# A change to a kernel

A Trainium2 kernel in raw Bass. Each change is traced through the code before it is run; then its result is given, and at the end why.

## The inputs

From the reference program:

~~~python
kernel_name = 'mk_xattn_ffn_d1_seqx_r8_2b48e6'
~~~

The reference program's inputs, by name, type and shape:

~~~text
x: float32 [4, 256, 256]
itok_BxS_13_99985: int32 [4, 256]
ctx_2048: float32 [4, 256, 256]
L0_ffn_gate_w: float32 [8, 256]
L0_ffn_expert_fc1: float32 [8, 176, 256]
L0_ffn_expert_fc2: float32 [8, 176, 256]
L0_ffn_expert_proj: float32 [8, 256, 176]
L0_ffn_shared_fc1: float32 [704, 256]
L0_ffn_shared_fc2: float32 [704, 256]
L0_ffn_shared_proj: float32 [256, 704]
L0_ffn_shared_gate_w: float32 [1, 256]
~~~

## The kernel

This version passes the check below. Parts that the changes do not touch are left out, as marked.

~~~python
from contextlib import ExitStack
import concourse.bass as bass
from concourse import mybir
ALU = mybir.AluOpType
ACT = mybir.ActivationFunctionType
AX = mybir.AxisListType
F32 = mybir.dt.float32
F32R = mybir.dt.float32r
BF16 = mybir.dt.bfloat16
I32 = mybir.dt.int32
U32 = mybir.dt.uint32
P = 128
D = 256
KD = D // P
TOK = 1024
NT = TOK // P
HALF = 512
TH = HALF // P
E1 = 4
F1 = 256
VOCAB = 12500
E2 = 8
F2 = 176
FS = 704
NJ1 = E1 * F1 // P
NJS = -(-FS // P)
WT = 3 * D
NB = F2 // 2
WU = KD * 2 * F2
WD = 2 * D
WX = WU + WD
NX = 2 * TOK // P + E2 - 1
ROW = D + 2
OOB = 4096.0
GW = 16
NG = 10
EPS = 1e-5
LAG = 2
NSTAGE = 2
CH = 4
LOADS = [(c, min(CH, NX - c)) for c in range(0, NX, CH)]
def schedule():
    h1 = [("u1", 0, j) for j in range(NJ1)], [("u1", 1, j) for j in range(NJ1)]
    sh = [("us", 0, j) for j in range(NJS)], [("us", 1, j) for j in range(NJS)]
    return ([("t", 0, 0), ("t", 1, 0)] + h1[0] + h1[1][:6] + [("t", 0, 0)] + h1[1][6:]
            + sh[0][:3] + [("t", 1, 0), ("r", 0, 0)] + sh[0][3:] + [("p", 0, 0)] + sh[1])
STEPS = schedule()
UNITS = [i for i, s in enumerate(STEPS) if s[0][0] == "u"]
T_STEPS = [i for i, s in enumerate(STEPS) if s[0] == "t"]
LAST_OF_GROUP = {"u1": NJ1 - 1, "us": NJS - 1}
def ends_group(u):
    kind, _, j = STEPS[UNITS[u]]
    return j == LAST_OF_GROUP[kind]
GROUP_END = [u for u in range(len(UNITS)) if ends_group(u)]
NORM_STEP = {2: UNITS[GROUP_END[0]] + LAG + 1, 3: UNITS[GROUP_END[1]] + LAG + 1}
def downs_after(i):
    n = len(STEPS)
    if i < n - 1:
        return [u for u, s in enumerate(UNITS) if s + LAG == i]
    return [u for u, s in enumerate(UNITS) if s + LAG >= i]
def group_of(u):
    return sum(ends_group(v) for v in range(u))
def first_of_group(u):
    return STEPS[UNITS[u]][2] == 0
def units_until(i):
    return sum(s < i for s in UNITS)
def t_index(i):
    return sum(s[0] == "t" for s in STEPS[:i])
def program(nc, x, ids, ctx_t, ws, wx, gate, out):
    with ExitStack() as ctx:
        def sb(name, shape, dt):
            return ctx.enter_context(nc.sbuf_tensor(name, shape, dt))
        def sem(name):
            return ctx.enter_context(nc.semaphore(name))
        w_hi = sb("w_hi", [P, E2 * WX], F32R)
        w_lo = sb("w_lo", [P, E2 * WX], F32R)
        W1 = E1 * KD * F1
# ... lines 78 to 83 left out
        g_lo = sb("g_lo", [P, KD, NG], F32R)
        stage = sb("stage", [P, NSTAGE, WX], F32)
        xs = sb("xs", [P, NT, D], F32)
        xn = sb("xn", [P, NT, ROW], F32)
        xt_hi = sb("xt_hi", [P, KD, TOK], F32R)
        xt_lo = sb("xt_lo", [P, KD, TOK], F32R)
        eid = sb("eid", [P, HALF], BF16)
        mask = sb("mask", [P, E1, TOK], BF16)
        work = sb("work", [P, 6, HALF], F32)
        PAIRS = work[:].rearrange("p (q t) c -> p q t c", q=3)
        sg = work[:, 0:2]
        sm = work[:, 2:4]
        hf = work[:, 4:6]
        idb = [work[:, h].bitcast(I32) for h in range(2)]
        h_hi = sb("h_hi", [P, 3, HALF], F32R)
        h_lo = sb("h_lo", [P, 3, HALF], F32R)
        xr = sb("xr", [P, 2, CH, ROW], F32)
        xp_hi, xp_lo = [a[:, :, 0:D].rearrange("p r (k n) -> p r k n", k=KD) for a in (h_hi, h_lo)]
        hp_hi, hp_lo = [a[0:NB, :, D:2 * D].rearrange("p r (b n) -> p r b n", b=2) for a in (h_hi, h_lo)]
        sp_ = sb("sp_", [P, 2, F2], F32)
# ... lines 104 to 122 left out
        gs = sb("gs", [P, NT], F32)
# ... lines 124 to 143 left out
        te2 = sb("te2", [P, NX], F32)
        te_i = sb("te_i", [P, NX], I32)
        row = sb("row", [P, NX], I32)
        slot = [[ctx.enter_context(nc.psum_tensor(f"slot{i}_{b}", [P, HALF], F32)) for b in range(3)]
                for i in range(2)]
        yb = [ctx.enter_context(nc.psum_tensor(f"y{b}", [P, 2, D], F32)) for b in range(TH // 2)]
        rows_in = nc.dram_tensor("rows_in", (NX * P, ROW), F32).ap()
        rows_out = nc.dram_tensor("rows_out", (2 * TOK, D), F32).ap()
        x_in = [sem(f"x_in{h}") for h in range(2)]
        g_in = sem("g_in")
        ids_in = [sem(f"ids_in{h}") for h in range(2)]
        stage_in = [sem(f"stage_in{i}") for i in range(NSTAGE)]
        consts = sem("consts")
        fill_ok = sem("fill_ok")
        filled = sem("filled")
        lo_pool = sem("lo_pool")
        lo_dve = sem("lo_dve")
        whi_ok = sem("whi_ok")
        ghi_ok = sem("ghi_ok")
        g_ok = sem("g_ok")
        ids_used = sem("ids_used")
        mask_ok = sem("mask_ok")
        ve_ok = sem("ve_ok")
        rstd_ok = sem("rstd_ok")
        nmr_ok = sem("nmr_ok")
        xn_ok = sem("xn_ok")
        z_ok = sem("z_ok")
        drained = sem("drained")
        thi_ok = sem("thi_ok")
        silu_ok = sem("silu_ok")
        sm_ok = sem("sm_ok")
        hhi_ok = sem("hhi_ok")
        hlo_ok = sem("hlo_ok")
        down_ok = sem("down_ok")
        y_free = sem("y_free")
        lg_ok = sem("lg_ok")
        exp_ok = sem("exp_ok")
# ... lines 181 to 199 left out
        chain = sem("chain")
        out_ok = sem("out_ok")
        stored = sem("stored")
        xf = x.rearrange("(t p) d -> p t d", p=P)
        of = out.rearrange("(t p) d -> p t d", p=P)
        NSTG = E1 + NJS + E2
        NPOOL = E1 + NJS + 4
        def stage_views(n):
            raw = stage[:, n % NSTAGE]
            if n < E1:
                raw = raw[:, 0:KD * F1].rearrange("p (k f) -> p k f", k=KD)
                return ctx_t[:, n], raw, w1_hi[:, n], w1_lo[:, n]
            if n < E1 + NJS:
                j = n - E1
                return ws[j], raw[:, 0:WT], ws_hi[:, j], ws_lo[:, j]
            e = n - E1 - NJS
            return wx[e], raw, wx_hi[:, e], wx_lo[:, e]
        def pair_buf(q):
            return PAIRS[:, q % 3]
        def split_done(eng, n):
            if n < NPOOL:
                eng.wait_ge(lo_pool, n + 1)
            else:
                eng.wait_ge(lo_dve, n - NPOOL + 1)
        block = ctx.enter_context(nc.Block())
        @block.sync
        def _(sp):
            for h in range(2):
                sp.dma_start(xs[:, TH * h:TH * h + TH], xf[:, TH * h:TH * h + TH]).then_inc(x_in[h], 16)
            for h in range(2):
                sp.dma_start(idb[h], ids[h * HALF:(h + 1) * HALF].partition_broadcast(P)).then_inc(ids_in[h], 16)
            for n in range(NSTG):
                if n >= NSTAGE:
                    split_done(sp, n - NSTAGE)
                src, dst, _, _ = stage_views(n)
                sp.dma_start(dst, src).then_inc(stage_in[n % NSTAGE], 16)
                if n == 1:
                    sp.dma_start(g_raw[:], gate).then_inc(g_in, 16)
                if n == 3:
                    sp.wait_ge(fill_ok, 2)
                    sp.dma_start(rows_in.rearrange("(j p) c -> p j c", p=P),
                                 fill[:].unsqueeze(1).broadcast_to([P, NX, ROW])).then_inc(filled, 16)
            sp.wait_ge(sent, 16 * 2 * NT)
            for c, (j0, nj) in enumerate(LOADS):
                if c >= 2:
                    sp.wait_ge(xt_ok, LOADS[c - 1][0])
                    sp.wait_ge(row_ok, LOADS[c - 1][0])
                sp.dma_start(xr[:, c % 2, 0:nj], rows_in.rearrange("(j p) c -> p j c", p=P)[:, j0:j0 + nj])\
                    .then_inc(rows_ok[c % 2], 16)
            for i in range(3):
                sp.wait_ge(back[i], 16 * len(range(i, NX, 3)))
            pairs = rows_out.rearrange("(t p k) d -> p t (k d)", p=P, k=2)
            for q in range(NT // 2):
                if q >= 3:
                    sp.wait_ge(out_ok, 2 * (q - 2))
                sp.dma_start(pair_buf(q), pairs[:, 2 * q:2 * q + 2]).then_inc(pair_in[q % 3], 16)
            for q in range(NT // 2):
                sp.wait_ge(out_ok, 2 * q + 2)
                sp.dma_start(of[:, 2 * q:2 * q + 2], xs[:, 2 * q:2 * q + 2]).then_inc(stored, 16)
            sp.wait_ge(stored, 16 * NT // 2)
        @block.gpsimd
        def _(pool):
# ... lines 262 to 266 left out
            nc.gpsimd.memset(fill[:, 0:D], 0.0).then_inc(fill_ok, 1)
            nc.gpsimd.memset(fill[:, D:ROW], OOB).then_inc(fill_ok, 1)
            nc.gpsimd.iota(iota8[:], pattern=[[1, E2]], base=0, channel_multiplier=0,
                           allow_small_or_imprecise_dtypes=True)
            nc.gpsimd.iota(iota_j[:], pattern=[[1, NX], [0, E2]], base=0, channel_multiplier=0,
                           allow_small_or_imprecise_dtypes=True)
            nc.gpsimd.iota(xn[:, :, D], pattern=[[2 * P, NT]], base=0, channel_multiplier=2,
                           allow_small_or_imprecise_dtypes=True).then_inc(consts, 1)
            pool.wait_ge(consts, 1)
            nc.gpsimd.affine_select(out=ident[:], in_=ident[:], compare_op=ALU.not_equal, fill=1.0,
                                    base=0, pattern=[[-1, P]], channel_multiplier=1)
            nc.gpsimd.affine_select(out=upper[:], in_=upper[:], compare_op=ALU.is_gt, fill=0.0, base=0,
                                    pattern=[[1, P]], channel_multiplier=-1).then_inc(consts, 1)
            def rstds(n):
                t = TH * (n % 2)
                pool.wait_ge(ve_ok, n + 1)
                nc.gpsimd.tensor_tensor(rstd[:, t:t + TH], ve[:, t:t + TH], half_neg[:],
                                        ALU.pow).then_inc(rstd_ok, 1)
            def split_lo(n):
                _, raw, hi, lo = stage_views(n)
                pool.wait_ge(whi_ok, n + 1)
                nc.gpsimd.tensor_tensor(lo, raw, hi.bitcast(F32), ALU.subtract).then_inc(lo_pool, 1)
            rstds(0)
            rstds(1)
            done = 0
            for _ in range(2):
                split_lo(done)
                done += 1
            n_norm = 2
            u = 0
            for i, (kind, h, j) in enumerate(STEPS):
                if kind == "u1":
                    pool.wait_ge(silu_ok, u + 1)
                    pool.wait_ge(mask_ok, h + 1)
                    if u >= 2:
                        pool.wait_ge(drained, UNITS[u - 2] + 1)
                    nc.gpsimd.tensor_tensor(sm[:, u % 2], sg[:, u % 2],
                                            mask[:, j * P // F1, h * HALF:(h + 1) * HALF],
                                            ALU.mult).then_inc(sm_ok, 1)
                    u += 1
                if done < NPOOL and kind == "u1":
                    split_lo(done)
                    done += 1
                if kind == "u1" and h == 1 and j == 2:
                    rstds(2)
                if kind == "us" and h == 0 and j == 1:
                    rstds(3)
            pool.wait_ge(place_ok, 1)
            pool.wait_ge(filled, 16)
            for t in range(NT):
                for k in range(2):
                    nc.gpsimd.indirect_dma_start(
                        out=rows_in, out_offset=bass.IndirectOffsetOnAxis(ap=place[:, k, t:t + 1].bitcast(U32), axis=0),
                        in_=xn[:, t], in_offset=None).then_inc(sent, 16)
            for j in range(NX):
                pool.wait_ge(yp_ok, j + 1)
                pool.wait_ge(row_ok, j + 1)
                nc.gpsimd.indirect_dma_start(
                    out=rows_out, out_offset=bass.IndirectOffsetOnAxis(ap=row[:, j:j + 1].bitcast(U32), axis=0),
                    in_=yp[:, j % 3], in_offset=None, bounds_check=2 * TOK - 1, oob_is_err=False)\
                    .then_inc(back[j % 3], 16)
        @block.scalar
        def _(act):
            def split_hi(n):
                _, raw, hi, _ = stage_views(n)
                if n == E1 + NJS + 6:
                    act.wait_ge(down_ok, 2 * NJ1)
                act.wait_ge(stage_in[n % NSTAGE], 16 * (n // NSTAGE + 1))
                nc.scalar.copy(hi, raw).then_inc(whi_ok, 1)
            def normalize(n):
                act.wait_ge(nmr_ok, n + 1)
                if n >= 2:
                    act.wait_ge(z_ok, T_STEPS[n - 2] + 1)
                for t in range(TH):
                    g = TH * (n % 2) + t
                    nc.scalar.activation(xn[:, g, 0:D], xs[:, g], ACT.Identity, bias=nmr[:, g:g + 1],
                                         scale=rstd[:, g:g + 1]).then_inc(xn_ok, 1)
# ... lines 344 to 348 left out
            def split_h(v):
                act.wait_ge(drained, UNITS[v] + 1)
                if v >= 3:
                    act.wait_ge(down_ok, v - 2)
                nc.scalar.copy(h_hi[:, v % 3], hf[:, v % 2]).then_inc(hhi_ok, 1)
            for i, (kind, h, j) in enumerate(STEPS):
                s = slot[i % 2]
                act.wait_ge(z_ok, i + 1)
                if kind == "t":
                    n = t_index(i)
                    cols = slice(h * HALF, (h + 1) * HALF)
                    for k in range(KD):
                        nc.scalar.copy(xt_hi[:, k, cols], s[k][:]).then_inc(thi_ok, 1)
                    if n == 0:
                        normalize(1)
                        split_hi(1)
                        done = 2
                elif kind == "r":
                    act.wait_ge(lg_ok, 1)
                    nc.scalar.activation(ee[:], lg[:], ACT.Exp).then_inc(exp_ok, 1)
                    nc.scalar.activation(eg[:], s[0][:, 0:NT * GW].rearrange("p (t g) -> p t g", g=GW)[:, :, E2],
                                         ACT.Exp, scale=-1.0).then_inc(exp_ok, 1)
                elif kind == "p":
                    pass
                else:
                    if u == 0:
                        act.wait_ge(mask_ok, 2)
                    if u >= 2:
                        act.wait_ge(drained, UNITS[u - 2] + 1)
                    nc.scalar.activation(sg[:, u % 2], s[0][:], ACT.Silu).then_inc(silu_ok, 1)
                    pending.append(u)
                    u += 1
                if len(pending) > 1 or (pending and kind in "trp"):
                    split_h(pending.pop(0))
                if done < NSTG and (kind == "u1" and done < NPOOL + 2 or kind == "us" and j % 2 and h + j > 1):
                    split_hi(done)
                    done += 1
                if i == NORM_STEP[2]:
                    normalize(2)
                if i == NORM_STEP[3]:
                    normalize(3)
                if i == 1:
                    act.wait_ge(g_in, 16)
                    nc.scalar.copy(g_hi[:], g_raw[:]).then_inc(ghi_ok, 1)
            for v in pending:
                split_h(v)
# ... lines 395 to 397 left out
            def rows_hi(j):
                act.wait_ge(xt_ok, j + 1)
                if j >= 3:
                    act.wait_ge(up_ok, j - 2)
                nc.scalar.copy(xp_hi[:, j % 3], slot[j % 2][0][:, 0:D].rearrange("p (k n) -> p k n", k=KD))\
                    .then_inc(xhi_ok, 1)
            def gate_silu(j):
                act.wait_ge(up_ok, j + 1)
                if j >= 2:
                    act.wait_ge(hp_ok, j - 1)
                nc.scalar.activation(sp_[:, j % 2], slot[j % 2][1][:, 0:F2], ACT.Silu).then_inc(sp_ok, 1)
            def hidden_hi(j):
                act.wait_ge(ht_ok, j + 1)
                if j >= 3:
                    act.wait_ge(yd_ok, j - 2)
                nc.scalar.copy(hp_hi[:, j % 3], slot[j % 2][2][0:NB, 0:D].rearrange("p (b n) -> p b n", b=2))\
                    .then_inc(hphi_ok, 1)
# ... lines 415 to 425 left out
        def _(dve):
            links = [0]
            def link(ins):
                links[0] += 1
                ins.then_inc(chain, 1)
                dve.wait_ge(chain, links[0])
            def statistics(n):
                t0 = TH * (n % 2)
                if n < 2:
                    dve.wait_ge(x_in[n], 16)
                for t in range(t0, t0 + TH):
                    last = nc.vector.bn_stats(st[:, t], xs[:, t])
                link(last)
                for t in range(t0, t0 + TH):
                    last = nc.vector.bn_aggr(mv[:, t], st[:, t])
                link(last)
                nc.vector.tensor_scalar(ve[:, t0:t0 + TH], mv[:, t0:t0 + TH, 1], EPS, None,
                                        ALU.add).then_inc(ve_ok, 1)
                dve.wait_ge(rstd_ok, n + 1)
                nc.vector.scalar_tensor_tensor(nmr[:, t0:t0 + TH], mv[:, t0:t0 + TH, 0], -1.0,
                                               rstd[:, t0:t0 + TH], ALU.mult, ALU.mult).then_inc(nmr_ok, 1)
            def masks(h):
                cols = slice(h * HALF, (h + 1) * HALF)
                dve.wait_ge(ids_in[h], 16)
                if h:
                    dve.wait_ge(mask_ok, 1)
                link(nc.vector.tensor_scalar(eid[:], idb[h], float(VOCAB // E1), None, ALU.is_ge))
                link(nc.vector.scalar_tensor_tensor(eid[:], idb[h], float(2 * (VOCAB // E1)), eid[:],
                                                    ALU.is_ge, ALU.add))
                nc.vector.scalar_tensor_tensor(eid[:], idb[h], float(3 * (VOCAB // E1)), eid[:],
                                               ALU.is_ge, ALU.add).then_inc(ids_used, 1)
                dve.wait_ge(ids_used, h + 1)
                for e in range(E1):
                    last = nc.vector.tensor_scalar(mask[:, e, cols], eid[:], float(e), None, ALU.is_equal)
                last.then_inc(mask_ok, 1)
            def split_h(v):
                dve.wait_ge(hhi_ok, v + 1)
                nc.vector.tensor_tensor(h_lo[:, v % 3], hf[:, v % 2], h_hi[:, v % 3].bitcast(F32),
                                        ALU.subtract).then_inc(hlo_ok, 1)
            def split_lo(n):
                _, raw, hi, lo = stage_views(n)
                dve.wait_ge(whi_ok, n + 1)
                nc.vector.tensor_tensor(lo, raw, hi.bitcast(F32), ALU.subtract).then_inc(lo_dve, 1)
            def drain_y(g, h):
                dve.wait_ge(down_ok, GROUP_END[g] + 1)
                for t in range(TH):
                    n = h * TH + t
                    y = yb[t // 2][:, t % 2]
                    if g in (2, 3):
                        ins = nc.vector.scalar_tensor_tensor(xs[:, n], y, gs[:, n:n + 1], xs[:, n],
                                                             ALU.mult, ALU.add)
                    else:
                        ins = nc.vector.tensor_tensor(xs[:, n], y, xs[:, n], ALU.add)
                ins.then_inc(y_free, 1)
            statistics(0)
            statistics(1)
            masks(0)
            masks(1)
            u = 0
            pending = []
            done = NPOOL
            for i, (kind, h, j) in enumerate(STEPS):
                s = slot[i % 2]
                dve.wait_ge(z_ok, i + 1)
                if kind == "t":
                    n = t_index(i)
                    cols = slice(h * HALF, (h + 1) * HALF)
                    for k in range(KD):
                        dve.wait_ge(thi_ok, KD * n + k + 1)
                        last = nc.vector.tensor_tensor(xt_lo[:, k, cols], s[k][:],
                                                       xt_hi[:, k, cols].bitcast(F32), ALU.subtract)
                    last.then_inc(drained, 1)
                    if n == 1:
                        dve.wait_ge(ghi_ok, 1)
                        nc.vector.tensor_tensor(g_lo[:], g_raw[:], g_hi[:].bitcast(F32),
                                                ALU.subtract).then_inc(g_ok, 1)
                elif kind == "r":
                    logit = s[0][:, 0:NT * GW].rearrange("p (t g) -> p t g", g=GW)
# ... lines 504 to 534 left out
                elif kind == "p":
# ... lines 536 to 542 left out
                    nc.vector.tensor_tensor(place_e[:], s[0][:, 0:NT * E2].rearrange("p (t e) -> p t e", e=E2),
                                            start[:].unsqueeze(1).broadcast_to([P, NT, E2]),
                                            ALU.add).then_inc(drained, 1)
                    dve.wait_ge(drained, i + 1)
                    for k in range(2):
                        last = nc.vector.tensor_tensor(oh[:, k], oh[:, k], place_e[:], ALU.mult)
# ... lines 549 to 554 left out
                    link(nc.vector.tensor_scalar(te[:], te[:], float(E2 - 1), None, ALU.min))
                    nc.vector.tensor_scalar(te2[:], te[:], 2.0, None, ALU.mult)
                    nc.vector.tensor_copy(te_i[:], te[:]).then_inc(tiles_ok, 1)
                    dve.wait_ge(tiles_ok, 1)
                else:
                    dve.wait_ge(silu_ok, u + 1)
                    if kind == "u1":
                        dve.wait_ge(sm_ok, u + 1)
                        a, b = sm[:, u % 2], s[0]
                    else:
                        a, b = sg[:, u % 2], s[1]
                    if u >= 2:
                        dve.wait_ge(hlo_ok, u - 1)
                    nc.vector.tensor_tensor(hf[:, u % 2], a, b[:],
                                            ALU.mult).then_inc(drained, 1)
                    pending.append(u)
                    u += 1
                if len(pending) > 1 or (pending and kind in "trp"):
                    split_h(pending.pop(0))
                if kind == "us" and j % 2 and done < NSTG:
                    split_lo(done)
                    done += 1
                for g, end in enumerate(GROUP_END):
                    if i == UNITS[end] + LAG and i < len(STEPS) - 1:
                        drain_y(g, STEPS[UNITS[end]][1])
                        if g < 2:
                            dve.wait_ge(y_free, g + 1)
                            statistics(2 + g)
            while done < NSTG:
                split_lo(done)
                done += 1
            for v in pending:
                split_h(v)
            drain_y(3, 1)
            def rows_lo(j):
                dve.wait_ge(xhi_ok, j + 1)
                nc.vector.tensor_tensor(xp_lo[:, j % 3], slot[j % 2][0][:, 0:D].rearrange("p (k n) -> p k n", k=KD),
                                        xp_hi[:, j % 3].bitcast(F32), ALU.subtract).then_inc(xlo_ok, 1)
            def row_numbers(j):
                c = j // CH
                dve.wait_ge(rows_ok[c % 2], 16 * (c // 2 + 1))
                tail = xr[:, c % 2, j % CH, D:ROW]
                nc.vector.scalar_tensor_tensor(row[:, j:j + 1], tail[:, 1:2], te2[:, j:j + 1], tail[:, 0:1],
                                               ALU.is_lt, ALU.add).then_inc(row_ok, 1)
            def hidden(j):
                dve.wait_ge(sp_ok, j + 1)
                if j >= 2:
                    dve.wait_ge(ht_ok, j - 1)
                nc.vector.tensor_tensor(hp[:, j % 2], sp_[:, j % 2], slot[j % 2][1][:, F2:2 * F2],
                                        ALU.mult).then_inc(hp_ok, 1)
            def hidden_lo(j):
                dve.wait_ge(hphi_ok, j + 1)
                nc.vector.tensor_tensor(hp_lo[:, j % 3], slot[j % 2][2][0:NB, 0:D].rearrange("p (b n) -> p b n", b=2),
                                        hp_hi[:, j % 3].bitcast(F32), ALU.subtract).then_inc(hplo_ok, 1)
            def result(j):
                dve.wait_ge(yd_ok, j + 1)
                if j >= 3:
                    dve.wait_ge(back[j % 3], 16 * (j // 3))
                nc.vector.tensor_copy(yp[:, j % 3], yb[j % 2][:, 0]).then_inc(yp_ok, 1)
# ... lines 614 to 625 left out
            for t in range(NT):
                q = t // 2
                dve.wait_ge(pair_in[q % 3], 16 * (q // 3 + 1))
                pair = pair_buf(q)[:, t % 2].rearrange("p (k d) -> p k d", k=2)
                link(nc.vector.scalar_tensor_tensor(xs[:, t], pair[:, 0], wt[:, t, 0:1], xs[:, t], ALU.mult, ALU.add))
                nc.vector.scalar_tensor_tensor(xs[:, t], pair[:, 1], wt[:, t, 1:2], xs[:, t], ALU.mult,
                                               ALU.add).then_inc(out_ok, 1)
        @block.tensor
        def _(pe):
            def three(ps, lhs, rhs, start, stop):
                (lh, ll), (rh, rl) = lhs, rhs
                nc.tensor.matmul(ps, lh, rh, start=start, stop=False, skip_group_check=True)
                nc.tensor.matmul(ps, lh, rl, start=False, stop=False, skip_group_check=True)
                return nc.tensor.matmul(ps, ll, rh, start=False, stop=stop, skip_group_check=True)
            def down(u):
                kind, h, j = STEPS[UNITS[u]]
                pe.wait_ge(hlo_ok, u + 1)
                g = group_of(u)
                if first_of_group(u) and g:
                    pe.wait_ge(y_free, g)
                for t in range(TH):
                    cols = slice(t * P, t * P + P)
                    if kind == "u1":
                        w = [a[:, j * P // F1, j % KD, :] for a in (w1_hi, w1_lo)]
                    else:
                        w = [a[:, j, 2 * D:3 * D] for a in (ws_hi, ws_lo)]
                    last = three(yb[t // 2][:, t % 2], [a[:, u % 3, cols] for a in (h_hi, h_lo)], w,
                                 first_of_group(u) and t % 2 == 0, ends_group(u))
                last.then_inc(down_ok, 1)
            for i, (kind, h, j) in enumerate(STEPS):
                s = slot[i % 2]
                if i >= 2:
                    pe.wait_ge(drained, i - 1)
                cols = slice(h * HALF, (h + 1) * HALF)
                if kind == "t":
                    n = t_index(i)
                    pe.wait_ge(xn_ok, TH * (n + 1))
                    pe.wait_ge(consts, 2)
                    for k in range(KD):
                        for t in range(TH):
                            last = nc.tensor.transpose(s[k][:, t * P:t * P + P], xn[:, h * TH + t, k * P:k * P + P],
                                                       ident[:])
                elif kind == "r":
                    pe.wait_ge(drained, T_STEPS[3] + 1)
                    pe.wait_ge(g_ok, 1)
                    for t in range(NT):
                        for k in range(KD):
# ... lines 673 to 702 left out
            def rows_t(j):
                c = j // CH
                pe.wait_ge(rows_ok[c % 2], 16 * (c // 2 + 1))
                if j < 2:
                    pe.wait_ge(drained, len(STEPS) - j % 2)
                else:
                    pe.wait_ge(xlo_ok, j - 1)
                for k in range(KD):
                    last = nc.tensor.transpose(slot[j % 2][0][:, k * P:k * P + P],
                                               xr[:, c % 2, j % CH, k * P:k * P + P], ident[:])
                last.then_inc(xt_ok, 1)
            def up(j, e):
                pe.wait_ge(xlo_ok, j + 1)
                if j >= 2:
                    pe.wait_ge(hp_ok, j - 1)
                for k in range(KD):
                    w = [a[:, bass.ds(e * WX + k * 2 * F2, 2 * F2)] for a in (w_hi, w_lo)]
                    last = three(slot[j % 2][1][:, 0:2 * F2], [a[:, j % 3, k] for a in (xp_hi, xp_lo)], w,
                                 k == 0, k == KD - 1)
                last.then_inc(up_ok, 1)
            def hidden_t(j):
                pe.wait_ge(hp_ok, j + 1)
                if j >= 2:
                    pe.wait_ge(hplo_ok, j - 1)
                for b in range(2):
                    last = nc.tensor.transpose(slot[j % 2][2][0:NB, b * P:b * P + P], hp[:, j % 2, b * NB:(b + 1) * NB],
                                               ident[:])
                last.then_inc(ht_ok, 1)
            def down_x(j, e):
                pe.wait_ge(hplo_ok, j + 1)
                if j >= 2:
                    pe.wait_ge(yp_ok, j - 1)
                else:
                    pe.wait_ge(y_free, 4)
                for b in range(2):
                    w = [a[0:NB, bass.ds(e * WX + WU + b * D, D)] for a in (w_hi, w_lo)]
                    last = three(yb[j % 2][:, 0], [a[:, j % 3, b] for a in (hp_hi, hp_lo)], w, b == 0, b == 1)
                last.then_inc(yd_ok, 1)
            rows_t(0)
            rows_t(1)
            pe.wait_ge(tiles_ok, 1)
            split_done(pe, NPOOL - 1)
            split_done(pe, NSTG - 1)
            expert = {}
            for j in range(NX + 2):
                if j < NX:
                    expert[j] = pe.value_load(te_i[0:1, j:j + 1])
                    up(j, expert[j])
                if j + 2 < NX:
                    rows_t(j + 2)
                if 1 <= j <= NX:
                    hidden_t(j - 1)
                if j >= 2:
                    down_x(j - 2, expert[j - 2])
def kernel(**inputs):
# ... lines 758 to 762 left out
    ids = np.ascontiguousarray(inputs["itok_BxS_13_99985"]).reshape(TOK)
    ctx_t = np.ascontiguousarray(np.asarray(inputs["ctx_2048"]).reshape(E1, F1, KD, P).transpose(3, 0, 2, 1))
    def blocks(a):
        a = a.reshape(*a.shape[:-1], KD, P)
        return np.moveaxis(a, -3, -1).swapaxes(-3, -2)
    def padded(a):
        return np.concatenate([a, np.zeros((NJS * P - FS, D), np.float32)]).reshape(NJS, P, D)
    ws = np.zeros((NJS, P, WT), np.float32)
# ... lines 771 to 773 left out
    wx = np.zeros((E2, P, WX), np.float32)
# ... lines 775 to 778 left out
    proj = np.asarray(inputs["L0_ffn_expert_proj"]).reshape(E2, D, 2, NB)
    wx[:, :NB, WU:] = proj.transpose(0, 3, 2, 1).reshape(E2, NB, WD)
    gate = np.zeros((P, KD, NG), np.float32)
    gate[:, :, :E2] = np.asarray(inputs["L0_ffn_gate_w"]).reshape(E2, KD, P).transpose(2, 1, 0)
    gate[:, :, E2] = np.asarray(inputs["L0_ffn_shared_gate_w"]).reshape(KD, P).T
    nc = bacc.Bacc("TRN2", target_bir_lowering=False, num_devices=1)
    arrays = {"x_in_dram": x, "ids_dram": ids, "ctx_t_dram": ctx_t, "ws_dram": ws, "wx_dram": wx, "gate_dram": gate}
    args = [nc.dram_tensor(k, a.shape, mb.dt.from_np(a.dtype), kind="ExternalInput").ap() for k, a in arrays.items()]
    out = nc.dram_tensor("out_dram", (TOK, D), mb.dt.float32, kind="ExternalOutput").ap()
    program(nc, *args, out)
    r = run_bass_kernel_spmd(nc, [arrays], core_ids=[0])
    return r.results[0]["out_dram"].reshape(inputs["x"].shape)
~~~

## The check

Each version is built for the chip and then run in the instruction-level simulator with its race detector on. The run must end, and the outputs must be finite and agree with the reference within bounds. A version can fail by a data race, a semaphore race, a deadlock, NaN or inf, wrong values, a read of memory that it has not written, or a refusal by the build. The simulator fills memory that was never written with NaN and refuses most reads of bytes that still belong to an earlier tile.

## Change 1, to the kernel above

~~~diff
--- before.py
+++ after.py
@@ -47,12 +47,12 @@
 STEPS = schedule()
 UNITS = [i for i, s in enumerate(STEPS) if s[0][0] == "u"]
 T_STEPS = [i for i, s in enumerate(STEPS) if s[0] == "t"]
-LAST_OF_GROUP = {"u1": NJ1 - 1, "us": NJS - 1}
 def ends_group(u):
     kind, _, j = STEPS[UNITS[u]]
-    return j == LAST_OF_GROUP[kind]
+    return j % (F1 // P) == F1 // P - 1 if kind == "u1" else j == NJS - 1
 GROUP_END = [u for u in range(len(UNITS)) if ends_group(u)]
-NORM_STEP = {2: UNITS[GROUP_END[0]] + LAG + 1, 3: UNITS[GROUP_END[1]] + LAG + 1}
+NG1 = 2 * E1
+NORM_STEP = {n: UNITS[GROUP_END[E1 * (n - 1) - 1]] + LAG + 1 for n in (2, 3)}
 def downs_after(i):
     n = len(STEPS)
     if i < n - 1:
@@ -61,7 +61,7 @@
 def group_of(u):
     return sum(ends_group(v) for v in range(u))
 def first_of_group(u):
-    return STEPS[UNITS[u]][2] == 0
+    return u == 0 or ends_group(u - 1)
 def units_until(i):
     return sum(s < i for s in UNITS)
 def t_index(i):
@@ -87,14 +87,13 @@
         xn = sb("xn", [P, NT, ROW], F32)
         xt_hi = sb("xt_hi", [P, KD, TOK], F32R)
         xt_lo = sb("xt_lo", [P, KD, TOK], F32R)
-        eid = sb("eid", [P, HALF], BF16)
-        mask = sb("mask", [P, E1, TOK], BF16)
+        idt = sb("idt", [P, NT], I32)
+        eid = sb("eid", [P, NT], F32)
+        mask = sb("mask", [P, E1, NT], F32)
         work = sb("work", [P, 6, HALF], F32)
         PAIRS = work[:].rearrange("p (q t) c -> p q t c", q=3)
         sg = work[:, 0:2]
-        sm = work[:, 2:4]
-        hf = work[:, 4:6]
-        idb = [work[:, h].bitcast(I32) for h in range(2)]
+        hf = work[:, 2:4]
         h_hi = sb("h_hi", [P, 3, HALF], F32R)
         h_lo = sb("h_lo", [P, 3, HALF], F32R)
         xr = sb("xr", [P, 2, CH, ROW], F32)
@@ -147,22 +146,20 @@
         slot = [[ctx.enter_context(nc.psum_tensor(f"slot{i}_{b}", [P, HALF], F32)) for b in range(3)]
                 for i in range(2)]
         yb = [ctx.enter_context(nc.psum_tensor(f"y{b}", [P, 2, D], F32)) for b in range(TH // 2)]
+        ybanks = [yb, [slot[i][2][:].rearrange("p (t d) -> p t d", t=2) for i in range(2)]]
         rows_in = nc.dram_tensor("rows_in", (NX * P, ROW), F32).ap()
         rows_out = nc.dram_tensor("rows_out", (2 * TOK, D), F32).ap()
         x_in = [sem(f"x_in{h}") for h in range(2)]
         g_in = sem("g_in")
-        ids_in = [sem(f"ids_in{h}") for h in range(2)]
+        ids_in = sem("ids_in")
         stage_in = [sem(f"stage_in{i}") for i in range(NSTAGE)]
         consts = sem("consts")
         fill_ok = sem("fill_ok")
         filled = sem("filled")
-        lo_pool = sem("lo_pool")
-        lo_dve = sem("lo_dve")
+        lo_ok = sem("lo_ok")
         whi_ok = sem("whi_ok")
         ghi_ok = sem("ghi_ok")
         g_ok = sem("g_ok")
-        ids_used = sem("ids_used")
-        mask_ok = sem("mask_ok")
         ve_ok = sem("ve_ok")
         rstd_ok = sem("rstd_ok")
         nmr_ok = sem("nmr_ok")
@@ -171,7 +168,6 @@
         drained = sem("drained")
         thi_ok = sem("thi_ok")
         silu_ok = sem("silu_ok")
-        sm_ok = sem("sm_ok")
         hhi_ok = sem("hhi_ok")
         hlo_ok = sem("hlo_ok")
         down_ok = sem("down_ok")
@@ -203,7 +199,6 @@
         xf = x.rearrange("(t p) d -> p t d", p=P)
         of = out.rearrange("(t p) d -> p t d", p=P)
         NSTG = E1 + NJS + E2
-        NPOOL = E1 + NJS + 4
         def stage_views(n):
             raw = stage[:, n % NSTAGE]
             if n < E1:
@@ -217,22 +212,19 @@
         def pair_buf(q):
             return PAIRS[:, q % 3]
         def split_done(eng, n):
-            if n < NPOOL:
-                eng.wait_ge(lo_pool, n + 1)
-            else:
-                eng.wait_ge(lo_dve, n - NPOOL + 1)
+            eng.wait_ge(lo_ok, n + 1)
         block = ctx.enter_context(nc.Block())
         @block.sync
         def _(sp):
             for h in range(2):
                 sp.dma_start(xs[:, TH * h:TH * h + TH], xf[:, TH * h:TH * h + TH]).then_inc(x_in[h], 16)
-            for h in range(2):
-                sp.dma_start(idb[h], ids[h * HALF:(h + 1) * HALF].partition_broadcast(P)).then_inc(ids_in[h], 16)
             for n in range(NSTG):
                 if n >= NSTAGE:
                     split_done(sp, n - NSTAGE)
                 src, dst, _, _ = stage_views(n)
                 sp.dma_start(dst, src).then_inc(stage_in[n % NSTAGE], 16)
+                if n == 0:
+                    sp.dma_start(idt[:], ids).then_inc(ids_in, 16)
                 if n == 1:
                     sp.dma_start(g_raw[:], gate).then_inc(g_in, 16)
                 if n == 3:
@@ -285,26 +277,15 @@
             def split_lo(n):
                 _, raw, hi, lo = stage_views(n)
                 pool.wait_ge(whi_ok, n + 1)
-                nc.gpsimd.tensor_tensor(lo, raw, hi.bitcast(F32), ALU.subtract).then_inc(lo_pool, 1)
+                nc.gpsimd.tensor_tensor(lo, raw, hi.bitcast(F32), ALU.subtract).then_inc(lo_ok, 1)
             rstds(0)
             rstds(1)
             done = 0
             for _ in range(2):
                 split_lo(done)
                 done += 1
-            n_norm = 2
-            u = 0
             for i, (kind, h, j) in enumerate(STEPS):
-                if kind == "u1":
-                    pool.wait_ge(silu_ok, u + 1)
-                    pool.wait_ge(mask_ok, h + 1)
-                    if u >= 2:
-                        pool.wait_ge(drained, UNITS[u - 2] + 1)
-                    nc.gpsimd.tensor_tensor(sm[:, u % 2], sg[:, u % 2],
-                                            mask[:, j * P // F1, h * HALF:(h + 1) * HALF],
-                                            ALU.mult).then_inc(sm_ok, 1)
-                    u += 1
-                if done < NPOOL and kind == "u1":
+                if done < NSTG and (kind == "u1" or kind == "us" and (h, j) > (0, 1)):
                     split_lo(done)
                     done += 1
                 if kind == "u1" and h == 1 and j == 2:
@@ -371,8 +352,6 @@
                 elif kind == "p":
                     pass
                 else:
-                    if u == 0:
-                        act.wait_ge(mask_ok, 2)
                     if u >= 2:
                         act.wait_ge(drained, UNITS[u - 2] + 1)
                     nc.scalar.activation(sg[:, u % 2], s[0][:], ACT.Silu).then_inc(silu_ok, 1)
@@ -380,7 +359,7 @@
                     u += 1
                 if len(pending) > 1 or (pending and kind in "trp"):
                     split_h(pending.pop(0))
-                if done < NSTG and (kind == "u1" and done < NPOOL + 2 or kind == "us" and j % 2 and h + j > 1):
+                if done < NSTG and (kind == "u1" or kind == "us" and (h, j) > (0, 0)):
                     split_hi(done)
                     done += 1
                 if i == NORM_STEP[2]:
@@ -444,46 +423,34 @@
                 dve.wait_ge(rstd_ok, n + 1)
                 nc.vector.scalar_tensor_tensor(nmr[:, t0:t0 + TH], mv[:, t0:t0 + TH, 0], -1.0,
                                                rstd[:, t0:t0 + TH], ALU.mult, ALU.mult).then_inc(nmr_ok, 1)
-            def masks(h):
-                cols = slice(h * HALF, (h + 1) * HALF)
-                dve.wait_ge(ids_in[h], 16)
-                if h:
-                    dve.wait_ge(mask_ok, 1)
-                link(nc.vector.tensor_scalar(eid[:], idb[h], float(VOCAB // E1), None, ALU.is_ge))
-                link(nc.vector.scalar_tensor_tensor(eid[:], idb[h], float(2 * (VOCAB // E1)), eid[:],
-                                                    ALU.is_ge, ALU.add))
-                nc.vector.scalar_tensor_tensor(eid[:], idb[h], float(3 * (VOCAB // E1)), eid[:],
-                                               ALU.is_ge, ALU.add).then_inc(ids_used, 1)
-                dve.wait_ge(ids_used, h + 1)
+            def masks():
+                dve.wait_ge(ids_in, 16)
+                link(nc.vector.tensor_scalar(eid[:], idt[:], float(VOCAB // E1), None, ALU.is_ge))
+                for k in (2, 3):
+                    link(nc.vector.scalar_tensor_tensor(eid[:], idt[:], float(k * (VOCAB // E1)), eid[:],
+                                                        ALU.is_ge, ALU.add))
                 for e in range(E1):
-                    last = nc.vector.tensor_scalar(mask[:, e, cols], eid[:], float(e), None, ALU.is_equal)
-                last.then_inc(mask_ok, 1)
+                    last = nc.vector.tensor_scalar(mask[:, e], eid[:], float(e), None, ALU.is_equal)
+                link(last)
             def split_h(v):
                 dve.wait_ge(hhi_ok, v + 1)
                 nc.vector.tensor_tensor(h_lo[:, v % 3], hf[:, v % 2], h_hi[:, v % 3].bitcast(F32),
                                         ALU.subtract).then_inc(hlo_ok, 1)
-            def split_lo(n):
-                _, raw, hi, lo = stage_views(n)
-                dve.wait_ge(whi_ok, n + 1)
-                nc.vector.tensor_tensor(lo, raw, hi.bitcast(F32), ALU.subtract).then_inc(lo_dve, 1)
             def drain_y(g, h):
                 dve.wait_ge(down_ok, GROUP_END[g] + 1)
+                if g:
+                    dve.wait_ge(y_free, g)
                 for t in range(TH):
                     n = h * TH + t
-                    y = yb[t // 2][:, t % 2]
-                    if g in (2, 3):
-                        ins = nc.vector.scalar_tensor_tensor(xs[:, n], y, gs[:, n:n + 1], xs[:, n],
-                                                             ALU.mult, ALU.add)
-                    else:
-                        ins = nc.vector.tensor_tensor(xs[:, n], y, xs[:, n], ALU.add)
+                    y = ybanks[g % 2][t // 2][:, t % 2]
+                    weight = mask[:, g % E1, n:n + 1] if g < NG1 else gs[:, n:n + 1]
+                    ins = nc.vector.scalar_tensor_tensor(xs[:, n], y, weight, xs[:, n], ALU.mult, ALU.add)
                 ins.then_inc(y_free, 1)
             statistics(0)
             statistics(1)
-            masks(0)
-            masks(1)
+            masks()
             u = 0
             pending = []
-            done = NPOOL
             for i, (kind, h, j) in enumerate(STEPS):
                 s = slot[i % 2]
                 dve.wait_ge(z_ok, i + 1)
@@ -558,34 +525,24 @@
                     dve.wait_ge(tiles_ok, 1)
                 else:
                     dve.wait_ge(silu_ok, u + 1)
-                    if kind == "u1":
-                        dve.wait_ge(sm_ok, u + 1)
-                        a, b = sm[:, u % 2], s[0]
-                    else:
-                        a, b = sg[:, u % 2], s[1]
+                    b = s[0] if kind == "u1" else s[1]
                     if u >= 2:
                         dve.wait_ge(hlo_ok, u - 1)
-                    nc.vector.tensor_tensor(hf[:, u % 2], a, b[:],
+                    nc.vector.tensor_tensor(hf[:, u % 2], sg[:, u % 2], b[:],
                                             ALU.mult).then_inc(drained, 1)
                     pending.append(u)
                     u += 1
                 if len(pending) > 1 or (pending and kind in "trp"):
                     split_h(pending.pop(0))
-                if kind == "us" and j % 2 and done < NSTG:
-                    split_lo(done)
-                    done += 1
                 for g, end in enumerate(GROUP_END):
                     if i == UNITS[end] + LAG and i < len(STEPS) - 1:
                         drain_y(g, STEPS[UNITS[end]][1])
-                        if g < 2:
+                        if g in (E1 - 1, NG1 - 1):
                             dve.wait_ge(y_free, g + 1)
-                            statistics(2 + g)
-            while done < NSTG:
-                split_lo(done)
-                done += 1
+                            statistics(2 + g // E1)
             for v in pending:
                 split_h(v)
-            drain_y(3, 1)
+            drain_y(NG1 + 1, 1)
             def rows_lo(j):
                 dve.wait_ge(xhi_ok, j + 1)
                 nc.vector.tensor_tensor(xp_lo[:, j % 3], slot[j % 2][0][:, 0:D].rearrange("p (k n) -> p k n", k=KD),
@@ -641,15 +598,15 @@
                 kind, h, j = STEPS[UNITS[u]]
                 pe.wait_ge(hlo_ok, u + 1)
                 g = group_of(u)
-                if first_of_group(u) and g:
-                    pe.wait_ge(y_free, g)
+                if first_of_group(u) and g >= 2:
+                    pe.wait_ge(y_free, g - 1)
                 for t in range(TH):
                     cols = slice(t * P, t * P + P)
                     if kind == "u1":
                         w = [a[:, j * P // F1, j % KD, :] for a in (w1_hi, w1_lo)]
                     else:
                         w = [a[:, j, 2 * D:3 * D] for a in (ws_hi, ws_lo)]
-                    last = three(yb[t // 2][:, t % 2], [a[:, u % 3, cols] for a in (h_hi, h_lo)], w,
+                    last = three(ybanks[g % 2][t // 2][:, t % 2], [a[:, u % 3, cols] for a in (h_hi, h_lo)], w,
                                  first_of_group(u) and t % 2 == 0, ends_group(u))
                 last.then_inc(down_ok, 1)
             for i, (kind, h, j) in enumerate(STEPS):
@@ -724,6 +681,8 @@
                 pe.wait_ge(hp_ok, j + 1)
                 if j >= 2:
                     pe.wait_ge(hplo_ok, j - 1)
+                else:
+                    pe.wait_ge(y_free, NG1 + 2)
                 for b in range(2):
                     last = nc.tensor.transpose(slot[j % 2][2][0:NB, b * P:b * P + P], hp[:, j % 2, b * NB:(b + 1) * NB],
                                                ident[:])
@@ -733,7 +692,7 @@
                 if j >= 2:
                     pe.wait_ge(yp_ok, j - 1)
                 else:
-                    pe.wait_ge(y_free, 4)
+                    pe.wait_ge(y_free, NG1 + 2)
                 for b in range(2):
                     w = [a[0:NB, bass.ds(e * WX + WU + b * D, D)] for a in (w_hi, w_lo)]
                     last = three(yb[j % 2][:, 0], [a[:, j % 3, b] for a in (hp_hi, hp_lo)], w, b == 0, b == 1)
@@ -741,12 +700,13 @@
             rows_t(0)
             rows_t(1)
             pe.wait_ge(tiles_ok, 1)
-            split_done(pe, NPOOL - 1)
             split_done(pe, NSTG - 1)
+            regs = [pe.alloc_register(f"expert{j}") for j in range(NX)]
+            nc.tensor.load(regs, te_i[0:1, 0:NX])
             expert = {}
             for j in range(NX + 2):
                 if j < NX:
-                    expert[j] = pe.value_load(te_i[0:1, j:j + 1])
+                    expert[j] = nc.tensor.snap(regs[j], min_val=0, max_val=E2 - 1)
                     up(j, expert[j])
                 if j + 2 < NX:
                     rows_t(j + 2)
@@ -782,7 +742,7 @@
     gate[:, :, :E2] = np.asarray(inputs["L0_ffn_gate_w"]).reshape(E2, KD, P).transpose(2, 1, 0)
     gate[:, :, E2] = np.asarray(inputs["L0_ffn_shared_gate_w"]).reshape(KD, P).T
     nc = bacc.Bacc("TRN2", target_bir_lowering=False, num_devices=1)
-    arrays = {"x_in_dram": x, "ids_dram": ids, "ctx_t_dram": ctx_t, "ws_dram": ws, "wx_dram": wx, "gate_dram": gate}
+    arrays = {"x_in_dram": x, "ids_dram": ids.reshape(NT, P).T.copy(), "ctx_t_dram": ctx_t, "ws_dram": ws, "wx_dram": wx, "gate_dram": gate}
     args = [nc.dram_tensor(k, a.shape, mb.dt.from_np(a.dtype), kind="ExternalInput").ap() for k, a in arrays.items()]
     out = nc.dram_tensor("out_dram", (TOK, D), mb.dt.float32, kind="ExternalOutput").ap()
     program(nc, *args, out)
~~~

### Trace

1. Hunks in order.
 - Constants: `ends_group` closes a u1 group every `F1 // P` = 2 units; `NG1 = 8`; `NORM_STEP` and `first_of_group` are recast.
 - SBUF: `idt`, `eid`, `mask` become token-per-partition tiles; `sm` and `idb` go; `hf` moves to `work[:, 2:4]`.
 - PSUM: `ybanks` adds `slot[0][2]` and `slot[1][2]` as a second y buffer.
 - Semaphores: one `ids_in`, one `lo_ok`; `ids_used`, `mask_ok`, `sm_ok`, `lo_pool`, `lo_dve`, `NPOOL` go.
 - SP: ids arrive by one DMA after stage load 0.
 - Pool: the mask product is removed; all `split_lo` go here under a new condition.
 - ACT: the `mask_ok` wait is removed; `split_hi` gets a new condition.
 - DVE: `masks()`, `drain_y` weighted by mask or `gs`, no `split_lo`.
 - PE: `down` uses `ybanks` and waits `g - 1`; `hidden_t` and `down_x` wait `y_free` 10; experts are loaded into registers.
 - Host: ids are transposed to [128, 8].

2. Step numbers. NJ1 = 8 and NJS = 6. STEPS: t at 0, 1; half 0 u1 at 2..9; half 1 u1 at 10..15; t at 16; u1 at 17, 18; us at 19, 20, 21; t 22; r 23; us 24..26; p 27; us 28..33. So u0..7 = 2..9, u8..13 = 10..15, u14 = 17, u15 = 18, u16.. = 19... GROUP_END is 1, 3, 5, 7, 9, 11, 13, 15, 21, 27: ten groups. NORM_STEP is {2: 9+3 = 12, 3: 18+3 = 21}, the same values as before.

3. Mask layout. The host's `ids.reshape(NT, P).T` puts token t*128+p at [p, t], matching `"(t p) d -> p t d"`. `down` has `h[:, cols]` as stationary operand, so output partitions are tokens. Group g holds expert j*P//F1 = g % 4 and half g//4, so `mask[:, g % E1, n:n + 1]` scales the right rows. The down product is linear, so masking afterwards gives the same sum.

4. Do mask readers see finished bytes? `idt` is written under `ids_in` and DVE waits 16; each update of `eid` goes through `link`; `link(last)` completes the masks before any `drain_y`. Closed. Removing ACT's `mask_ok` wait protected `idb` inside `work`, which no longer exists.

5. sg and hf. ACT overwrites `sg[:, u % 2]` after `drained >= UNITS[u - 2] + 1`, DVE's read. DVE overwrites hf after `hlo_ok >= u - 1`, which itself followed `hhi_ok`, so ACT's read is over. `PAIRS` DMAs come after the `back` waits, behind `yp_ok`, after every hf read. No fault here.

6. y buffers. Group 0 goes to yb, group 1 to slot bank 2, alternately. First unit of g = 2 waits `y_free >= 1`, drain 0. Drain 0 runs at DVE step 5, drain 3 at 11, drain 7 at 20, drain 8 at 28, drain 9 after the loop. Drain g reads one pair of banks while PE writes the other, so no same-bank access arises. The start flag is on t even only; the Trainium skill's PSUM page says a matmul without first_mm overwrites where the bit is clear, so t odd starts correctly. Whether lines 504 to 534 and 673 to 702 use `slot[...][2]` is left out.

7. xs chain. `drain_y` waits `y_free >= g` before touching xs again, so the previous drain's adds have completed; `statistics(2)` waits 4 and `statistics(3)` waits 8. `normalize(0)` finished before step 2's unit through `xn_ok` and the transposes. It holds.

8. The weight splits on Pool. NSTG = 4 + 6 + 8 = 18. Two are done up front, then one per u1 unit: 16 more make 18, all inside u1. Each waits `whi_ok >= n + 1`, so Pool follows ACT.

9. The weight splits on ACT. `done = 2` after step 0 (the start of this counter is in lines 344 to 348; `done = 2` is printed). The new condition is `done < NSTG and (kind == "u1" or ...)`. Unit 0 (step 2) gives `split_hi(2)`; unit k gives `split_hi(2 + k)`; unit 7 gives 9; unit 13 (step 15) gives 15; unit 14 (step 17) gives `split_hi(16)`.

10. What does n = 16 wait for? The unchanged lines read `if n == E1 + NJS + 6:` and `act.wait_ge(down_ok, 2 * NJ1)`. E1 + NJS + 6 = 16, and the wait is for 16. `down_ok` rises once per unit, so 16 needs `down(15)`, unit 15 at step 18.

11. Can `down(15)` finish while ACT stands at step 17? It waits `hlo_ok >= 16`; DVE's `split_h(15)` waits `hhi_ok >= 16`; that is ACT's `split_h(15)`, which stands after ACT's Silu of unit 15 in step 18. Both are later in ACT's own program than the wait. Even unit 14 is not split yet: step 16 is a t and emptied `pending`, so at step 17 `pending` is [14], `len(pending) > 1` is false, and no `split_h(14)` is issued. `down_ok` stops at 14.

12. Does another engine supply the missing increments? Only `last.then_inc(down_ok, 1)` in PE's `down` is printed. PE cannot pass `hlo_ok >= 15`. DVE at step 18 waits `silu_ok >= 16`, ACT has given 15. Pool waits `whi_ok >= 17` for its split 16. SP waits `split_done(16)` after the last stage load, or soon after for `sent`. All stand still.

13. Was it so before? The old text had `kind == "u1" and done < NPOOL + 2` with NPOOL = 14, so u1 units stopped at done = 16. The next split, n = 16, came at us j = 3 of half 0, step 24, after step 20 where `down(15)` is issued. The removed bound was what kept the wait satisfiable; the new us clause never gets used, since 2 + 16 = 18.

14. Remaining places. `hidden_t` and `down_x` for j < 2 wait `y_free >= 10`, exactly ten drains. `split_done(pe, NSTG - 1)` waits `lo_ok` 18, the total. `nc.tensor.load(regs, te_i[0:1, 0:NX])` follows `tiles_ok`; 23 registers are asked for, and the Trainium skill does not say how many an engine has. SBUF use shrinks with mask and eid.

15. Weighing. Data layout, banks and xs order close. The circular wait of ACT on `down_ok >= 16` at step 17 holds on every schedule, because it is ACT's own program order; the possible refusal over registers rests on no printed line. The forecast is a hang.

Verdict before the run: it deadlocks (chance of passing: 3 in 100).

### Result

The version deadlocked.

~~~text
DeadlockException: Deadlock detected!
simulate(): machine quiescent with 8 timeline(s) still parked — deadlock:
  Core 0: ACT waits for PE, PE waits for DVE, DVE waits for ACT.
  Core 0: ACT is stuck at I-494 (EventSemaphore, just before kernel.py:316): down_ok (Sem123) is 14 and must be >= 16. PE I-1885 (Matmult, kernel.py:596) would add 1, but comes 12 instructions after I-1873, where PE is stuck; 13 more instructions would add to it.
  Core 0: PE is stuck at I-1873 (EventSemaphore, just before kernel.py:594): hlo_ok (Sem122) is 14 and must be >= 15. DVE I-998 (TensorTensor, kernel.py:437) would add 1, but comes 2 instructions after I-995, where DVE is stuck; 13 more instructions would add to it.
  Core 0: DVE is stuck at I-995 (EventSemaphore, just before kernel.py:531): silu_ok (Sem120) is 15 and must be >= 16. ACT I-498 (Activation, kernel.py:357) would add 1, but comes 3 instructions after I-494, where ACT is stuck; 12 more instructions would add to it.
  Core 0: PL is stuck at I-180 (TensorTensor, kernel.py:280): whi_ok (Sem110) is 16 and must be >= 17. ACT I-495 (TensorCopy, kernel.py:316) would add 1, but comes 1 instruction after I-494, where ACT is stuck; 1 more instruction would add to it.
  Core 0: SP is stuck at I-93 (DMACopy, kernel.py:239): sent (Sem130) is 0 and must be >= 256. PL I-189 (DMACopy, kernel.py:299) would add 16, but comes 5 instructions after I-180, where PL is stuck; 15 more instructions would add to it.
~~~

## Trying a fix

Steps 9 to 13 found this fault: I-494 is the wait of `split_hi(16)` for `down_ok` 16, stuck at 14. The trace's remaining stuck waits follow from it. The repair must restore the u1 bound and leave splits 16 and 17 to the us clause.

~~~diff
--- before.py
+++ after.py
@@ -360,5 +360,5 @@
                 if len(pending) > 1 or (pending and kind in "trp"):
                     split_h(pending.pop(0))
-                if done < NSTG and (kind == "u1" or kind == "us" and (h, j) > (0, 0)):
+                if done < NSTG and (kind == "u1" and done < E1 + NJS + 6 or kind == "us" and (h, j) > (0, 0)):
                     split_hi(done)
                     done += 1
~~~

ACT issues `split_hi(16)` at step 20, after `split_h(15)` at step 19 and the Silu of step 20, so `down(15)` can finish. Pool holds at split 16, then 17, before `rstds(3)`; ACT supplies 17 at step 21, ahead of `normalize(3)`, so no new circle forms. The open risk is code that has not run yet: the late drains into shared PSUM banks and the load of 23 registers. A pass is likely. Chance of passing: 87 in 100.

The patched version passed the check.

The run confirms that the bound on ACT's u1 clause cures the hang, and that the shared banks and the register load pass in the simulator; no chip ran it. The try speaks of drains into the shared banks; in the code `down` writes those banks and `drain_y` reads them. The wait for 16 stays. Given up is the placing of splits 16 and 17 inside u1. Pool's condition still lacks the bound, so `rstds(3)` stands behind `split_lo(17)`; this works because `split_hi(17)` precedes `normalize(3)` on ACT. Matching it is optional.

## Why change 1 failed

The rule is that an engine's wait must be met by increments that need nothing standing later in that engine's own order. Before the change, `done < NPOOL + 2` kept index 16 out of the u1 units. The rule comes from the code and the message. A chip would likely hang too (not run): the Trainium skill's "Debugging Trainium Hangs" names unsatisfiable semaphore waits as a cause.

The trace in hindsight. The forecast was right, and by the real cause: steps 9 to 11 decided it.

Step 12 is false in "SP waits `split_done(16)` after the last stage load". The last load is n = 17, whose wait comes before it and is `split_done(sp, n - NSTAGE)`, that is index 15, so `lo_ok` 16, which was reached. SP stood at `sent`, the alternative that the step also named.

Step 14's doubt about 23 registers is settled for the check, since the patched version keeps that load and passes. Step 6's doubt about bank 2 in left-out lines is likewise settled for the simulator only.

To carry over. When a change moves or unbounds work that is counted by `done`, recompute at which step each index falls, and check that the increments which any wait keyed to one index needs depend on nothing that stands later in the waiting engine's own order.
